# A change to a kernel

A Trainium2 kernel in raw Bass. Each change is traced through the code before it is run; then its result is given, and at the end why.

## The inputs

From the reference program:

~~~python
kernel_name = 'mk_xattn_seq_d1_seqx_r4_4a12cb'
~~~

The reference program's inputs, by name, type and shape:

~~~text
x: float32 [4, 512, 320]
ctx_2048: float32 [4, 512, 512]
fside_Bx4x4_0: float32 [4, 4, 4]
L0_xattn_w_q: float32 [320, 320]
L0_xattn_w_k: float32 [512, 320]
L0_xattn_w_v: float32 [512, 320]
L0_xattn_w_k_ip: float32 [512, 320]
L0_xattn_w_v_ip: float32 [512, 320]
L0_xattn_w_out: float32 [320, 320]
L0_xattn_b_out: float32 [320]
~~~

## The kernel

This version passes the check below. Parts that the changes do not touch are left out, as marked.

~~~python
import concourse.bass as bass
from concourse import mybir
from contextlib import ExitStack
def cross_attention_kernel(
    nc: bass.Bass,
    x: bass.AP,
    x_t: bass.AP,
    ctx_t: bass.AP,
    ctx_ip_t: bass.AP,
    bbox: bass.AP,
    w_q: bass.AP,
    w_k: bass.AP,
# ... lines 13 to 16 left out
    b_out: bass.AP,
    grid: bass.AP,
    eye: bass.AP,
# ... lines 20 to 26 stand in the diff
    B, S, D = x.shape
    C = ctx_t.shape[1]
    H, DH, NIP = 20, D // 20, 8
    T = ctx_t.shape[2] - NIP
    NEG = -10000.0
    GH = 4
    NG = H // GH
    NT = 4
    QT, KT = S // NT, T // NT
    HT = 128 // DH
# ... lines 37 to 44 stand in the diff
    WIDE = STEPS - LEAD + 1
    SCALE = float(DH) ** -0.5
    PLAN = {
        1: ("q", 0), 4: ("k", 0), 8: ("pt", 0), 10: ("mt", 1), 11: ("ips", 1), 12: ("pt", 1),
        13: ("q", 1), 16: ("k", 1), 21: ("oip", 0), 22: ("qk", 2), 26: ("mt", 2), 27: ("ips", 2),
        29: ("oip", 1), 34: ("oip", 2), 36: ("f", 0), 39: ("f", 1), 42: ("mt", 3), 43: ("ips", 3),
        44: ("v", 0), 48: ("v", 1), 52: ("v", 2), 58: ("mt", 4), 59: ("ips", 4), 60: ("v", 3),
        66: ("f", 2), 70: ("f", 3), 74: ("mt", 0), 75: ("ips", 0),
    }
    FIRST = {21: ("ips_first", 0), 36: ("vip", 0)}
    ENDING = {69: ("den", NG - 2), 70: ("num", NG - 2)}
    PIECES = {"q": ND, "k": NC, "qk": NC, "v": NC, "f": ND, "vip": NC}
    NEXT = ("q", "k", "qk", "v")
    LAST = ("pt", "oip", "f")
    BEFORE_MX = [("q", 0), ("k", 0), ("q", 1), ("k", 1), ("qk", 2), ("kip", 0)]
    PROLOGUE = BEFORE_MX + [("v", i) for i in range(NT - 1)] + [("mt", 0), ("v", NT - 1)]
    WARM_UP = 4
    EPILOGUE = [("pt", 0), ("pt", 1)] + [("oip", i) for i in range(ND)]
    PROJ = [("q", 0), ("k", 0), ("q", 1), ("k", 1), ("qk", 2)]
    NP = len(PROJ)
    def plan(has_last, has_next):
        def kept(task):
            if task[0] in NEXT or task in (("mt", 0), ("ips", 0)):
                return has_next
            return has_last or task[0] not in LAST
        kept_tasks = {at: task for at, task in PLAN.items() if kept(task)}
        if not has_last:
            kept_tasks.update(FIRST)
            kept_tasks[29] = kept_tasks.pop(11)
        if not has_next:
            kept_tasks[44] = kept_tasks.pop(66)
            kept_tasks[48] = kept_tasks.pop(70)
            kept_tasks[52] = kept_tasks.pop(59)
            kept_tasks.update(ENDING)
        return kept_tasks
    def by_piece(has_last, has_next):
        return {at + c: (task, c) for at, task in plan(has_last, has_next).items()
                for c in range(PIECES.get(task[0], 1))}
    def by_end(has_last, has_next):
        return {at + PIECES.get(task[0], 1) - 1: task for at, task in plan(has_last, has_next).items()}
    def batch_of(task, b):
        if task[0] in NEXT or task in (("mt", 0), ("ips", 0)):
            return b + 1
        return b - 1 if task[0] in LAST else b
    class Turns:
# ... lines 90 to 94 left out
        def bank(self, task):
            return (self.place[task] + self.odd) % 2
        def uses(self, task):
            return self.half + (self.place[task] + self.odd) // 2
# ... lines 99 to 109 left out
    PRO = Turns(PROLOGUE, 0, 0)
# ... lines 111 to 114 left out
    with ctx:
        def sb(name, shape, dt=fp32):
            return ctx.enter_context(nc.sbuf_tensor(name, shape, dt))
        def pb(name):
            return ctx.enter_context(nc.psum_tensor(name, [128, 512], fp32))
        def sem(name):
            return ctx.enter_context(nc.semaphore(name))
        wq = sb("wq", [128, ND, D])
        wk = sb("wk", [128, NC, D])
        wv = sb("wv", [128, NC, D])
# ... lines 125 to 144 stand in the diff
        den = sb("den", [128, ND, S])
        denc = sb("denc", [128, 2, GH * S // 128])
        oT = sb("oT", [128, ND, S])
        xres = sb("xres", [128, NT, D])
        ob = sb("ob", [128, NT, D])
# ... lines 150 to 158 stand in the diff
        ips = sb("ips", [128, NT, H * NIP])
        ipp = sb("ipp", [128, NT, H * NIP])
        ipmax = sb("ipmax", [128, NT * H])
        ipden = sb("ipden", [128, NT * H])
        pT = sb("pT", [128, 2, S])
        boxes = sb("boxes", [128, B, 4, 4])
        gxy = sb("gxy", [128, NT, 2])
# ... lines 166 to 173 stand in the diff
        st_bank = [pb(f"st_bank{i}") for i in range(2)]
        mx_bank = [pb(f"mx_bank{i}") for i in range(2)]
        pv_bank = [pb(f"pv_bank{i}") for i in range(2)]
        work = [pb(f"work{i}") for i in range(2)]
        wide_bank = st_bank + mx_bank
        tail_bank = mx_bank + st_bank
        x_in, c_in, xres_in = sem("x_in"), sem("c_in"), sem("xres_in")
# ... lines 181 to 192 stand in the diff
        mx_done, mx_read = sem("mx_done"), sem("mx_read")
        m_step, m_parts = sem("m_step"), sem("m_parts")
        m_rows = sem("m_rows")
        st_done, exp_done, pv_done = sem("st_done"), sem("exp_done"), sem("pv_done")
        og_made, og_out = sem("og_made"), sem("og_out")
        placed = [sem(f"placed{t}") for t in range(ND)]
        den_in = [sem("den_in_even"), sem("den_in_odd")]
        den_inv, den_out, normed = sem("den_inv"), sem("den_out"), sem("normed")
        kip_first, kip_step, kip_parts, kip_out, kip_in = (sem("kip_first"), sem("kip_step"),
# ... lines 202 to 209 left out
        picked, tail_inverted, tail_normed, tail_made, tail_f, tail_ob = (
            sem("picked"), sem("tail_inverted"), sem("tail_normed"), sem("tail_made"),
            sem("tail_f"), sem("tail_ob"))
# ... lines 213 to 215 left out
        def _(sp):
            def ready(v):
                if not isinstance(v, int):
# ... lines 219 to 237 stand in the diff
                tile, r = (2 * t + kind, 0) if rows == 128 else (NP - 1, kind * rows)
                stack, width = (qst, S) if kind == 0 else (kst, T)
                stored_parts = ready(16 * (b + 1))
                if units_done is not None:
                    units_done = ready(units_done)
                sp.wait_ge(parts_out[tile], stored_parts)
                if units_done is None:
# ... lines 245 to 263 stand in the diff
                sp.dma_start(og_d[g].rearrange("j c d s -> (j c d) s"), og[:, g % 2]).then_inc(og_out, 16)
            def place_output(b, g, tn=None):
                n = NG * b + g
                t, r = g // 2, (g % 2) * GH * DH
                read = ("oip", t)
                over = g % 2 == 0 and tn is not None and tn.has(read)
                stored_group, uses = ready(16 * (n + 1)), ready(tn.uses(read) + 1) if over else None
# ... lines 271 to 275 left out
            def spread_den(b, g):
# ... lines 277 to 281 left out
                sp.dma_start(den[r:r + GH * DH, t, :],
                             den_d[g].unsqueeze(1).broadcast_to([GH, DH, S])).then_inc(placed[t], 16)
            def load_residual(b):
                if not (isinstance(b, int) and b == 0):
                    sp.wait_ge(stored, 16 * NT * b)
                sp.dma_start(xres[:, :, :], x[b].rearrange("(n p) d -> p n d", p=QT)).then_inc(xres_in, 16)
            def store_output(b, i, tn):
                sp.wait_ge(work_free[tn.bank(("f", i))], tn.uses(("f", i)) + 1)
                sp.dma_start(out[b, i * QT:(i + 1) * QT], ob[:, i]).then_inc(stored, 16)
            def stack_ip_keys():
                sp.wait_ge(kip_parts, 1)
                for t, rows in TILES:
                    sp.dma_start(kip_d[:, 128 * t:128 * t + rows].rearrange("i r m -> r i m"),
# ... lines 295 to 302 stand in the diff
            def lay_blocks(heads):
                sp.wait_ge(vip_out, 16)
                sp.wait_ge(zeroed_p, 3)
# ... lines 306 to 309 left out
            def iteration(b, has_last, has_next):
# ... lines 311 to 317 left out
                if not has_next:
                    spread_den(b - 1, NG - 2)
                if has_last:
# ... lines 321 to 337 stand in the diff
                    store_ip_values(tn)
# ... lines 339 to 343 left out
                if has_next:
# ... lines 345 to 357 left out
                            store_output(b - 1, i, tn)
# ... lines 359 to 365 stand in the diff
                        lay_blocks(range(16, 20))
# ... lines 367 to 376 left out
            sp.dma_start(wq[0:TILES[-1][1], ND - 1, :], w_q[256:D]).then_inc(wq_in, 16)
            load_x(0)
# ... lines 379 to 392 stand in the diff
            fill_stacks(2, 0, None)
            stack_ip_keys()
            for t, rows in TILES:
# ... lines 396 to 402 stand in the diff
                sp.wait_ge(tail_ob, i + 1)
# ... lines 404 to 410 stand in the diff
                other = [t for t in tasks if tn.bank(t) != tn.bank(which)]
                if other:
                    last = max(other, key=lambda t: tn.place[t])
                    pe.wait_ge(work_free[tn.bank(last)], tn.uses(last) + 1)
            def piece(which, c, b, tn):
                kind, i = which
                bank = work[tn.bank(which)]
                uses = tn.uses(which)
# ... lines 419 to 421 left out
                if kind == "q":
                    if i == 0 and c == 0:
                        pe.wait_ge(x_in, 16 * ND * (b + 1))
                    last = nc.tensor.matmul(bank[:, :], wq[:, c, 128 * i:128 * (i + 1)],
                                            xT[:, c, :], start=(c == 0), stop=ends)
                elif kind == "k":
                    if i == 0 and c == 0:
                        pe.wait_ge(c_in, 16 * (b + 1))
                    last = nc.tensor.matmul(bank[:, :], wk[:, c, 128 * i:128 * (i + 1)],
                                            cT[:, c, :], start=(c == 0), stop=ends)
                elif kind == "qk":
# ... lines 433 to 435 left out
                    last = nc.tensor.matmul(bank[64:128, :], wk[:, c, 128 * i:D], cT[:, c, :],
                                            start=(c == 0), stop=ends)
                elif kind == "v":
                    last = nc.tensor.matmul(bank[0:KT, 0:D], cT[:, c, i * KT:(i + 1) * KT], wv[:, c, :],
# ... lines 440 to 455 stand in the diff
                    cols = min(128, H * NIP - 128 * i)
                    for n in range(NT):
                        last = nc.tensor.transpose(bank[0:cols, n * QT:(n + 1) * QT],
                                                   ipp[:, n, 128 * i:128 * i + cols], idf[:, :])
                elif kind == "oip":
# ... lines 461 to 463 left out
                    last = nc.tensor.matmul(bank[0:TILES[i][1], :], vb[:, i, 0:TILES[i][1]], pT[:, i // 2, :],
                                            start=True, stop=True)
                elif kind == "f":
# ... lines 467 to 469 left out
                    last = nc.tensor.matmul(bank[:, 0:D], oT[:, c, i * QT:(i + 1) * QT], wo[:, c, :],
                                            start=(c == 0), stop=ends)
                elif kind in ("den", "num"):
                    pe.wait_ge(og_made, NG * b + i + 1)
                    pe.wait_ge(pick_made, 1)
                    last = nc.tensor.matmul(bank[64:64 + GH * DH, :], pick[:, 1 if kind == "den" else 0, :],
                                            og[:, i % 2, :], start=True, stop=True)
                elif kind == "kip":
                    pe.wait_ge(cip_in, 16)
                    pe.wait_ge(wip_in, 16)
                    for t, rows in TILES:
                        for cc in range(NC):
                            last = nc.tensor.matmul(bank[0:rows, t * B * NIP:(t + 1) * B * NIP],
                                                    wip[:, cc, 128 * t:128 * t + rows], cipT[:, cc, :],
                                                    start=(cc == 0), stop=(cc == NC - 1))
                elif kind == "vip":
                    if c == 0:
                        pe.wait_ge(wip_in, 32)
                    last = nc.tensor.matmul(bank[0:B * NIP, 0:D], cipT[:, c, :], wip[:, c, :],
                                            start=(c == 0), stop=ends)
                if ends:
                    last.then_inc(work_done, 1)
            def task(which, b, tn):
                for c in range(PIECES.get(which[0], 1)):
                    piece(which, c, b, tn)
            def st(b, s, j, wide, first_wide):
                g, kt = s // NT, s % NT
# ... lines 497 to 503 stand in the diff
                    pe.wait_ge(exp_done, i - 3)
# ... lines 505 to 521 stand in the diff
                if kt == 0:
                    pe.wait_ge(values_made, NG * b + g + 1)
# ... lines 524 to 526 left out
                pe.wait_ge(exp_done, UNITS * b + (s + 1) * SLOTS)
                for j in range(GH):
                    last = nc.tensor.matmul(pv_bank[g % 2][32 * j:32 * (j + 1), :], vaug[:, kt, g * GH + j, :],
                                            P[:, s % 2, j, :], start=(kt == 0), stop=(kt == NT - 1))
                last.then_inc(pv_done, 1)
            def iteration(b, has_last, has_next):
                tn = turns(b, has_last, has_next)
                pieces = by_piece(has_last, has_next)
                for s in range(STEPS):
                    wide = not has_next and s >= WIDE
# ... lines 537 to 553 stand in the diff
                                pv(b - 1, STEPS - 1)
# ... lines 555 to 557 left out
            pe.wait_ge(zeroed_v, 1)
# ... lines 559 to 574 left out
            for u in range(NT, LEAD):
                for j in range(SLOTS):
                    mx(0, u, j)
# ... lines 578 to 584 stand in the diff
            pe.wait_ge(og_made, NG * B)
# ... lines 586 to 604 left out
        def _(act):
            def copy_out(dst, src, which, tn):
                nc.scalar.activation(dst, src, ACT.Copy).then_inc(work_free[tn.bank(which)], 1)
            def task(which, b, tn):
# ... lines 609 to 613 left out
                if which in PROJ:
# ... lines 615 to 621 stand in the diff
                    copy_out(vst[:, i, :], bank[0:KT, 0:D], which, tn)
# ... lines 623 to 630 stand in the diff
                    nc.scalar.activation(ips[:, :, i * GH * NIP:(i + 1) * GH * NIP],
                                         bank[:, 0:NT * GH * NIP].rearrange("p (n c) -> p n c", n=NT),
                                         ACT.Copy, scale=SCALE).then_inc(work_free[tn.bank(which)], 1)
                elif kind == "pt":
                    cols = min(128, H * NIP - 128 * i)
# ... lines 636 to 642 stand in the diff
            def exp(b, s, j, wide):
                i = UNITS * b + s * SLOTS + j
# ... lines 645 to 681 left out
            act.dma_start(gxy[:, :, :], grid.rearrange("(n p) c -> p n c", p=QT)).then_inc(box_in, 16)
# ... lines 683 to 685 left out
            for which in PROLOGUE:
                task(which, 0, PRO)
# ... lines 688 to 694 stand in the diff
        def _(dve):
            def task(which, b, tn):
# ... lines 697 to 699 left out
                bank = work[tn.bank(which)]
# ... lines 701 to 718 stand in the diff
                    dve.wait_ge(normed, ND * b + i + 1)
                    nc.vector.tensor_tensor(oT[0:rows, i, :], bank[0:rows, :], num[0:rows, i, :],
                                            ALU.add).then_inc(free, 1)
# ... lines 722 to 733 left out
                elif kind == "num":
                    dve.wait_ge(work_done, tn.done(which))
                    before = ("den", i)
                    dve.wait_ge(work_free[tn.bank(before)], tn.uses(before) + 1)
                    nc.vector.tensor_tensor(num[64:128, i // 2, :], bank[64:128, :], tail_inv[64:128, :],
                                            ALU.mult).then_inc(free, 1)
                elif kind == "kip":
# ... lines 741 to 777 stand in the diff
                    for i in (NT - 2, NT - 1):
                        dve.wait_ge(work_free[tn.bank(("v", i))], tn.uses(("v", i)) + 1)
                if isinstance(b, int) and b == 0:
                    dve.wait_ge(zeroed_p, 4)
                else:
                    dve.wait_ge(pv_done, STEPS * (b - 1) + NT * (g + 1))
# ... lines 784 to 831 left out
                            nc.vector.reciprocal(ipden[:, :], ipden[:, :]).then_inc(ip_inv, 1)
            nc.vector.memset(pT[:, 1, :], 0.0).then_inc(zeroed_v, 1)
            for padded in (xT, wq, wo, oT):
                nc.vector.memset(padded[TILES[-1][1]:128, ND - 1, :], 0.0).then_inc(zeroed_v, 1)
            dve.wait_ge(box_in, 32)
            for e, (corner, axis, op) in enumerate(((0, 0, ALU.is_ge), (1, 1, ALU.is_ge), (2, 0, ALU.is_le), (3, 1, ALU.is_le))):
                for b in range(B):
                    nc.vector.tensor_tensor(
# ... lines 840 to 843 left out
            nc.vector.tensor_tensor(compared[:, 0], compared[:, 0], compared[:, 1], ALU.mult).then_inc(box_step, 1)
# ... lines 845 to 851 left out
            nc.vector.tensor_scalar(mask_rows[:, :, 4:8], inside, 1.0, -NEG, ALU.subtract, ALU.mult).then_inc(mask_made, 1)
            dve.wait_ge(box_step, 4 * B + 4)
            nc.vector.tensor_scalar(mask_rows[:, :, 0:4], anyin[:, :].unsqueeze(2).broadcast_to([128, B * NT, 4]),
                                    NEG, None, ALU.mult).then_inc(mask_made, 1)
# ... lines 856 to 862 stand in the diff
                for j in range(SLOTS):
                    row_max(0, u, j)
            cut_maxima(0, 0)
            for u in range(NT, LEAD):
                for j in range(SLOTS):
                    row_max(0, u, j)
# ... lines 869 to 875 stand in the diff
                q = slice(i * QT, (i + 1) * QT)
                nc.vector.reciprocal(tail_inv[0:rows, q], pv_bank[1][0:rows, q]).then_inc(tail_inverted, 1)
# ... lines 878 to 883 left out
                nc.vector.tensor_tensor(oT[0:rows, ND - 1, q], work[EPI.bank(("oip", ND - 1))][0:rows, q],
                                        tail_num[0:rows, q], ALU.add).then_inc(tail_made, 1)
# ... lines 886 to 888 left out
            rows = GH * DH
# ... lines 890 to 908 left out
            tail_output(2)
# ... lines 910 to 922 stand in the diff
                nc.gpsimd.tensor_tensor(out=num[0:rows, t], in0=num[0:rows, t], in1=den[0:rows, t],
                                        op=ALU.mult).then_inc(normed, 1)
            def add_bias(b):
                pool.wait_ge(xres_in, 16 * (b + 1))
                nc.gpsimd.tensor_tensor(out=xres[:, :, :], in0=xres[:, :, :],
                                        in1=bias[:, :].unsqueeze(1).broadcast_to([128, NT, D]),
                                        op=ALU.add).then_inc(res_made, 1)
            heads = ipp[:, :, :].rearrange("p n (h k) -> p (n h) k", k=NIP)
            def mask_scores(b, tn):
# ... lines 932 to 934 left out
                for n in range(NT):
                    last = nc.gpsimd.tensor_tensor(
# ... lines 937 to 948 left out
            def lay_ip_values(b, tn):
                if isinstance(b, int) and b == 0:
                    pool.wait_ge(vblocks_in, 16 * H)
                if tn.has(("oip", 2)):
                    pool.wait_ge(work_done, tn.done(("oip", 2)))
                nc.gpsimd.tensor_copy(vb[:, :, :], vblocks[:, b, :, :]).then_inc(vb_made, 1)
# ... lines 955 to 970 stand in the diff
                else:
# ... lines 972 to 979 left out
                else:
                    pool.wait_ge(placed[1], 64 * (b + 1) - 32)
# ... lines 982 to 1001 stand in the diff
        'L0_xattn_w_k_ip', 'L0_xattn_w_v_ip', 'L0_xattn_w_out', 'L0_xattn_b_out']
# ... lines 1003 to 1011 left out
        args.append(nc.dram_tensor(name, a.shape, _mybir.dt.from_np(a.dtype), kind="ExternalInput").ap())
# ... lines 1013 to 1021 left out
    width = next(w for w in range(int(seq ** 0.5), seq + 1) if seq % w == 0)
# ... lines 1023 to 1035 left out
~~~

## The check

Each version is built for the chip and then run in the instruction-level simulator with its race detector on. The run must end, and the outputs must be finite and agree with the reference within bounds. A version can fail by a data race, a semaphore race, a deadlock, NaN or inf, wrong values, a read of memory that it has not written, or a refusal by the build. The simulator fills memory that was never written with NaN and refuses most reads of bytes that still belong to an earlier tile. The race detector takes semaphore waits and drains, with what follows from them, as order. Queue order serves between TensorE's matmuls and transposes, except in the row-tile case below; on another engine it does not order a compute instruction's write after an earlier compute instruction's read, whatever the distance. It also counts as data races, when nothing orders them, two engines on one PSUM bank and 32-partition quadrant, reads included; two matmuls from different row tiles of one tiling mode into one bank and quadrant; and two Pool instructions in which different Q7 cores both read or both write the same 16 partitions, the cores being counted from each operand's start partition. A wait on an engine's compute instruction covers its earlier compute instructions. Most reads of SBUF or PSUM bytes last written under another tensor's name are refused, padding included.

## Change 1, to the kernel above

~~~diff
--- before.py
+++ after.py
@@ -20,7 +20,7 @@
     out: bass.AP,
 ):
     fp32 = mybir.dt.float32
-    bf16 = mybir.dt.bfloat16
+    f32r = mybir.dt.float32r
     ALU = mybir.AluOpType
     ACT = mybir.ActivationFunctionType
     AX = mybir.AxisListType
@@ -37,8 +37,11 @@
     NC = C // 128
     TILES = [(t, min(128, D - 128 * t)) for t in range((D + 127) // 128)]
     ND = len(TILES)
-    PAIRS = [(0, 0), (1, 0), (2, 0), (0, 1), (1, 1), (0, 2), (1, 2)]
+    PARTS = 2
+    PAIRS = [(0, 0), (0, 1), (1, 0)]
     SR = DH * len(PAIRS)
+    HALF = 64
+    FILLS = 2 * 2 * len(PAIRS)
     STEPS, SLOTS = NG * NT, GH
     UNITS = STEPS * SLOTS
     LEAD = 6
@@ -125,20 +128,17 @@
         wo = sb("wo", [128, ND, D])
         bias = sb("bias", [128, D])
         idf = sb("idf", [128, 128])
-        idb = sb("idb", [128, 128], bf16)
         pick = sb("pick", [128, 2, GH * DH])
         xT = sb("xT", [128, ND, S])
         cT = sb("cT", [128, NC, T + NIP])
-        parts = sb("parts", [128, NP, 3, S], bf16)
-        resid = sb("resid", [128, 2, S])
-        qst = sb("qst", [128, H, S], bf16)
-        kst = sb("kst", [128, H, T], bf16)
+        parts = sb("parts", [128, NP, PARTS, S])
+        qst = sb("qst", [128, H // 2, S])
+        kst = sb("kst", [128, H // 2, T])
         vst = sb("vst", [KT, NT, D])
         vaug = sb("vaug", [KT, NT, H, 2 * DH])
-        mrow = sb("mrow", [128, GH * NT])
-        mres = sb("mres", [128, GH * NT])
-        mparts = sb("mparts", [128, 3 * GH * NT], bf16)
-        mT = sb("mT", [3 * GH * NT, 128], bf16)
+        mrow = sb("mrow", [128, 2, GH * NT])
+        mparts = sb("mparts", [128, 2, PARTS, GH // 2 * NT])
+        mT = sb("mT", [PARTS * GH * NT, 128])
         P = sb("P", [KT, 2, GH, S])
         og = sb("og", [128, 2, S])
         num = sb("num", [128, ND, S])
@@ -150,9 +150,9 @@
         tail_inv = sb("tail_inv", [128, S])
         tail_num = sb("tail_num", [128, S])
         cipT = sb("cipT", [128, NC, B * NIP])
-        kipr = sb("kipr", [128, ND, B * NIP])
-        kipp = sb("kipp", [128, 3, ND, B * NIP], bf16)
-        kipst = sb("kipst", [SR, H, B * NIP], bf16)
+        kipp = sb("kipp", [128, PARTS, ND, B * NIP])
+        kipst = sb("kipst", [128, H // 2, B * NIP])
+        spare = sb("spare", [1, 1])
         vips = sb("vips", [B * NIP, D])
         vblocks = sb("vblocks", [128, B, ND, 128])
         vb = sb("vb", [128, ND, 128])
@@ -166,8 +166,8 @@
         compared = sb("compared", [128, 4, B * NT * 4])
         anyin = sb("anyin", [128, B * NT])
         mask = sb("mask", [128, B, NT, NIP])
-        parts_d = nc.dram_tensor("parts_scratch", [NP, 3, 128, S], bf16, kind="Internal").ap()
-        kip_d = nc.dram_tensor("kip_scratch", [3, D, B * NIP], bf16, kind="Internal").ap()
+        parts_d = nc.dram_tensor("parts_scratch", [NP, PARTS, 128, S], fp32, kind="Internal").ap()
+        kip_d = nc.dram_tensor("kip_scratch", [PARTS, D, B * NIP], fp32, kind="Internal").ap()
         vip_d = nc.dram_tensor("vip_scratch", [B * NIP, D], fp32, kind="Internal").ap()
         den_d = nc.dram_tensor("den_scratch", [NG, GH, S], fp32, kind="Internal").ap()
         og_d = nc.dram_tensor("og_scratch", [NG, GH, 2, DH, S], fp32, kind="Internal").ap()
@@ -181,12 +181,10 @@
         wq_in, wk_in, wv_in, wo_in = sem("wq_in"), sem("wk_in"), sem("wv_in"), sem("wo_in")
         wip_in, eye_in, box_in, cip_in, bias_in = (sem("wip_in"), sem("eye_in"), sem("box_in"),
                                                    sem("cip_in"), sem("bias_in"))
-        zeroed_v, zeroed_p, idb_made = sem("zeroed_v"), sem("zeroed_p"), sem("idb_made")
+        zeroed_v, zeroed_p = sem("zeroed_v"), sem("zeroed_p")
         work_done = sem("work_done")
         work_free = [sem(f"work_free{i}") for i in range(2)]
         first_part = sem("first_part")
-        parts_made = sem("parts_made")
-        second_part = sem("second_part")
         parts_out = [sem(f"parts_out{i}") for i in range(NP)]
         stacked = [sem(f"stacked{t}") for t in range(ND)]
         values_made = sem("values_made")
@@ -219,19 +217,17 @@
                     sp.lower_val(v)
                 return v
             def after_next(b):
-                if isinstance(b, int):
-                    return b + 2
-                return (b + 2 - b // (B - 2)).with_bounds(min_val=3, max_val=B - 1)
+                return b + 2
             def load_x(b):
                 for t, rows in TILES:
                     sp.dma_start(xT[0:rows, t, :], x_t[b, 128 * t:128 * t + rows]).then_inc(x_in, 16)
             def load_ctx(b):
                 sp.dma_start(cT[:, :, :], ctx_t[b].rearrange("(c p) n -> p c n", p=128)).then_inc(c_in, 16)
-            def store_parts(i, b):
-                cut, read = ready(NP * b + i + 1), ready(16 * 2 * len(PAIRS) * b)
-                sp.wait_ge(parts_made, cut)
-                if not (isinstance(b, int) and b == 0):
-                    sp.wait_ge(stacked[i // 2], read)
+            def store_parts(i, b, tn):
+                which = PROJ[i]
+                sp.wait_ge(work_free[tn.bank(which)], tn.uses(which) + 1)
+                if b > 0:
+                    sp.wait_ge(stacked[i // 2], 16 * FILLS * b)
                 sp.dma_start(parts_d[i].rearrange("i r s -> r i s"), parts[:, i]).then_inc(parts_out[i], 16)
             def fill_stack(kind, t, b, units_done):
                 rows = TILES[t][1]
@@ -245,19 +241,26 @@
                     sp.wait_ge(zeroed_p, 2)
                 else:
                     sp.wait_ge(st_done, units_done)
+                pairs_of_heads = slice(t * HT // 2, (t * HT + rows // DH) // 2)
                 for slot, pair in enumerate(PAIRS):
-                    sp.dma_start(
-                        stack[slot * DH:(slot + 1) * DH, t * HT:t * HT + rows // DH, :],
-                        parts_d[tile, pair[kind], r:r + rows, 0:width].rearrange("(h d) s -> d h s", d=DH),
-                    ).then_inc(stacked[t], 16)
+                    for odd in range(2):
+                        at = odd * HALF + slot * DH
+                        sp.dma_start(
+                            stack[at:at + DH, pairs_of_heads, :],
+                            parts_d[tile, pair[kind], r:r + rows, 0:width].rearrange(
+                                "(h two d) s -> two d h s", two=2, d=DH)[odd],
+                        ).then_inc(stacked[t], 16)
             def fill_stacks(t, b, units_done):
                 fill_stack(0, t, b, units_done)
                 fill_stack(1, t, b, units_done)
             def put_maxima(g, tn):
                 which = ("mt", g)
                 sp.wait_ge(work_free[tn.bank(which)], tn.uses(which) + 1)
-                sp.dma_start(qst[SR:SR + 3, g * GH:(g + 1) * GH, :].rearrange("i h s -> i (h s)"),
-                             mT[:, :]).then_inc(m_rows, 16)
+                rows = PARTS * GH // 2 * NT
+                for odd in range(2):
+                    at = odd * HALF + SR
+                    sp.dma_start(qst[at:at + PARTS, g * GH // 2:(g + 1) * GH // 2, :].rearrange("i h s -> i (h s)"),
+                                 mT[odd * rows:(odd + 1) * rows, :]).then_inc(m_rows, 16)
             def store_group(b, g):
                 n = NG * b + g
                 sp.wait_ge(og_made, n + 1)
@@ -295,8 +298,10 @@
                                  kipp[0:rows, :, t]).then_inc(kip_out, 16)
                 sp.wait_ge(kip_out, 16 * ND)
                 for slot, pair in enumerate(PAIRS):
-                    sp.dma_start(kipst[slot * DH:(slot + 1) * DH, :, :],
-                                 kip_d[pair[1]].rearrange("(h d) m -> d h m", d=DH)).then_inc(kip_in, 16)
+                    for odd in range(2):
+                        at = odd * HALF + slot * DH
+                        sp.dma_start(kipst[at:at + DH, :, :],
+                                     kip_d[pair[1]].rearrange("(h two d) m -> two d h m", two=2, d=DH)[odd]).then_inc(kip_in, 16)
             def store_ip_values(tn):
                 sp.wait_ge(work_free[tn.bank(("vip", 0))], tn.uses(("vip", 0)) + 1)
                 sp.dma_start(vip_d, vips[:, :]).then_inc(vip_out, 16)
@@ -321,17 +326,18 @@
                     spread_den(b - 1, NG - 1)
                     fill_stacks(2, b, UNITS * b)
                 if has_next:
-                    store_parts(0, b + 1)
-                    store_parts(1, b + 1)
+                    store_parts(0, b + 1, tn)
+                    store_parts(1, b + 1, tn)
                 put_maxima(2, tn)
                 store_group(b, 0)
                 place_output(b, 0, tn)
                 if has_next:
                     fill_stacks(0, b + 1, UNITS * b + 8 * SLOTS)
                     for i in range(2, NP):
-                        store_parts(i, b + 1)
+                        store_parts(i, b + 1, tn)
                     sp.wait_ge(work_done, tn.done(("qk", 2)))
-                    load_x(after_next(b))
+                    if after_next(b) < B:
+                        load_x(after_next(b))
                 spread_den(b, 0)
                 put_maxima(3, tn)
                 if not has_last:
@@ -359,7 +365,8 @@
                     put_maxima(0, tn)
                     place_output(b, 3, tn)
                     sp.wait_ge(work_done, tn.done(("v", NT - 1)))
-                    load_ctx(after_next(b))
+                    if after_next(b) < B:
+                        load_ctx(after_next(b))
                     if has_last:
                         store_output(b - 1, NT - 1, tn)
                     if not has_last:
@@ -379,14 +386,14 @@
             load_ctx(0)
             sp.dma_start(cipT[:, :, :], ctx_ip_t.rearrange("(c p) m -> p c m", p=128)).then_inc(cip_in, 16)
             sp.dma_start(idf[:, :], eye).then_inc(eye_in, 16)
-            store_parts(0, 0)
-            store_parts(1, 0)
+            store_parts(0, 0, PRO)
+            store_parts(1, 0, PRO)
             fill_stacks(0, 0, None)
             for i in range(2, NP):
-                store_parts(i, 0)
+                store_parts(i, 0, PRO)
             fill_stacks(1, 0, None)
             put_maxima(0, PRO)
-            sp.wait_ge(m_rows, 16)
+            sp.wait_ge(m_rows, 32)
             load_x(1)
             sp.wait_ge(work_done, PRO.done(("v", NT - 1)))
             load_ctx(1)
@@ -396,7 +403,7 @@
                 sp.dma_start(wo[0:rows, t, :], w_out[128 * t:128 * t + rows]).then_inc(wo_in, 16)
             sp.dma_start(bias[:, :], b_out.unsqueeze(0).broadcast_to([128, D])).then_inc(bias_in, 16)
             iteration(0, False, True)
-            with sp.Fori(1, B - 1) as b:
+            for b in range(1, B - 1):
                 iteration(b, True, True)
             iteration(B - 1, True, False)
             for i in range(NT):
@@ -404,7 +411,7 @@
                 sp.dma_start(out[B - 1, i * QT:(i + 1) * QT], ob[:, i]).then_inc(stored, 16)
             sp.wait_ge(stored, 16 * NT * B)
             for t in range(ND):
-                sp.wait_ge(stacked[t], 16 * 2 * len(PAIRS) * B)
+                sp.wait_ge(stacked[t], 16 * FILLS * B)
         @block.tensor
         def _(pe):
             def taken(tasks, which, tn):
@@ -440,16 +447,17 @@
                                             start=(c == 0), stop=ends)
                 elif kind == "mt":
                     pe.wait_ge(m_parts, NG * b + i + 1)
-                    last = nc.tensor.matmul(bank[0:3 * GH * NT, 0:128], mparts[:, :], idb[:, :], start=True, stop=True)
+                    last = nc.tensor.transpose(bank[0:PARTS * GH * NT, 0:128],
+                                               mparts[:, :, :, :].rearrange("p o i c -> p (o i c)"), idf[:, :])
                 elif kind in ("ips", "ips_first"):
                     if kind == "ips_first":
-                        pe.wait_ge(kip_in, 16 * len(PAIRS))
+                        pe.wait_ge(kip_in, 16 * 2 * len(PAIRS))
                     for n in range(NT):
                         for j in range(GH):
-                            h = i * GH + j
+                            h, at = i * GH + j, j % 2 * HALF
                             last = nc.tensor.matmul(bank[:, (n * GH + j) * NIP:(n * GH + j + 1) * NIP],
-                                                    qst[0:SR, h, n * QT:(n + 1) * QT],
-                                                    kipst[:, h, bass.ds(NIP * b, NIP)],
+                                                    qst[at:at + SR, h // 2, n * QT:(n + 1) * QT].bitcast(f32r),
+                                                    kipst[at:at + SR, h // 2, NIP * b:NIP * (b + 1)].bitcast(f32r),
                                                     start=True, stop=True)
                 elif kind == "pt":
                     pe.wait_ge(ip_probs, b + 1)
@@ -497,7 +505,7 @@
                 h = g * GH + j
                 i = UNITS * b + s * SLOTS + j
                 if kt == 0 and j == 0:
-                    pe.wait_ge(m_rows, 16 * (NG * b + g + 1))
+                    pe.wait_ge(m_rows, 32 * (NG * b + g + 1))
                 if first_wide and j >= 2:
                     pe.wait_ge(mx_read, UNITS * (b + 1))
                 elif wide and not first_wide:
@@ -505,17 +513,21 @@
                 elif not (isinstance(i, int) and i < 2):
                     pe.wait_ge(exp_done, i - 1)
                 bank = wide_bank[j] if wide else st_bank[j % 2]
-                nc.tensor.matmul(bank[0:KT, :], kst[:, h, kt * KT:(kt + 1) * KT], qst[:, h, :],
+                at = j % 2 * HALF
+                nc.tensor.matmul(bank[0:KT, :], kst[at:at + SR + PARTS, h // 2, kt * KT:(kt + 1) * KT].bitcast(f32r),
+                                 qst[at:at + SR + PARTS, h // 2, :].bitcast(f32r),
                                  start=True, stop=True).then_inc(st_done, 1)
             def mx(b, u, j):
                 g, n = u // NT, u % NT
-                h = g * GH + j
+                h = g * GH + (j ^ 1)
                 i = UNITS * b + u * SLOTS + j
                 if n == 0 and j == 0 and g % 2 == 0:
-                    pe.wait_ge(stacked[g // 2], 16 * 2 * len(PAIRS) * (b + 1))
+                    pe.wait_ge(stacked[g // 2], 16 * FILLS * (b + 1))
                 if not (isinstance(i, int) and i < 2):
                     pe.wait_ge(mx_read, i - 1)
-                nc.tensor.matmul(mx_bank[j % 2][:, 0:T], qst[0:SR, h, n * QT:(n + 1) * QT], kst[0:SR, h, :],
+                at = h % 2 * HALF
+                nc.tensor.matmul(mx_bank[j % 2][:, 0:T], qst[at:at + SR, h // 2, n * QT:(n + 1) * QT].bitcast(f32r),
+                                 kst[at:at + SR, h // 2, :].bitcast(f32r),
                                  start=True, stop=True).then_inc(mx_done, 1)
             def pv(b, s):
                 g, kt = s // NT, s % NT
@@ -537,17 +549,19 @@
                     if not has_next and s == STEPS - 1:
                         for which in EPILOGUE[:2]:
                             task(which, b, EPI)
-                    for j in range(SLOTS):
-                        st(b, s, j, wide, wide and s == WIDE)
-                        u = s + LEAD
-                        if u < STEPS:
-                            mx(b, u, j)
-                        elif has_next:
-                            mx(b + 1, u - STEPS, j)
-                        if s * SLOTS + j in pieces:
-                            which, c = pieces[s * SLOTS + j]
-                            piece(which, c, batch_of(which, b), tn)
-                        if j == (3 if wide else 1):
+                    u = s + LEAD
+                    for first in range(0, SLOTS, 2):
+                        for j in (first, first + 1):
+                            st(b, s, j, wide, wide and s == WIDE)
+                            if u < STEPS:
+                                mx(b, u, j)
+                            elif has_next:
+                                mx(b + 1, u - STEPS, j)
+                        for j in (first, first + 1):
+                            if s * SLOTS + j in pieces:
+                                which, c = pieces[s * SLOTS + j]
+                                piece(which, c, batch_of(which, b), tn)
+                        if first == (2 if wide else 0):
                             if s > 0:
                                 pv(b, s - 1)
                             elif has_last:
@@ -578,7 +592,7 @@
                     if u == NT:
                         piece(("v", NT - 1), j, 0, PRO)
             iteration(0, False, True)
-            with pe.Fori(1, B - 1) as b:
+            for b in range(1, B - 1):
                 iteration(b, True, True)
             iteration(B - 1, True, False)
             task(("oip", 1), B - 1, EPI)
@@ -615,7 +629,7 @@
                     n = PROJ.index(which)
                     if not (isinstance(b, int) and b == 0):
                         act.wait_ge(parts_out[n], 16 * b)
-                    nc.scalar.activation(parts[:, n, 0, :], bank[:, :], ACT.Copy).then_inc(first_part, 1)
+                    nc.scalar.activation(parts[:, n, 0, :].bitcast(f32r), bank[:, :], ACT.Copy).then_inc(first_part, 1)
                 elif kind == "v":
                     if i == 0 and not (isinstance(b, int) and b == 0):
                         act.wait_ge(values_made, NG * b)
@@ -623,8 +637,8 @@
                 elif kind == "mt":
                     n = NG * b + i
                     if not (isinstance(n, int) and n == 0):
-                        act.wait_ge(m_rows, 16 * n)
-                    copy_out(mT[:, :], bank[0:3 * GH * NT, 0:128], which, tn)
+                        act.wait_ge(m_rows, 32 * n)
+                    copy_out(mT[:, :], bank[0:PARTS * GH * NT, 0:128], which, tn)
                 elif kind in ("ips", "ips_first"):
                     if not (isinstance(b, int) and b == 0):
                         act.wait_ge(ip_masked, b)
@@ -636,7 +650,7 @@
                     copy_out(pT[0:cols, i, :], bank[0:cols, :], which, tn)
                 elif kind == "kip":
                     for t, rows in TILES:
-                        nc.scalar.activation(kipp[0:rows, 0, t], bank[0:rows, t * B * NIP:(t + 1) * B * NIP],
+                        nc.scalar.activation(kipp[0:rows, 0, t].bitcast(f32r), bank[0:rows, t * B * NIP:(t + 1) * B * NIP],
                                              ACT.Copy).then_inc(kip_first, 1)
                 elif kind == "vip":
                     copy_out(vips[:, :], bank[0:B * NIP, 0:D], which, tn)
@@ -688,7 +702,7 @@
                 if which == ("v", 0):
                     act.dma_start(wip[:, :, :], w_v_ip.rearrange("(c p) d -> p c d", p=128)).then_inc(wip_in, 16)
             iteration(0, False, True)
-            with act.Fori(1, B - 1) as b:
+            for b in range(1, B - 1):
                 iteration(b, True, True)
             iteration(B - 1, True, False)
         @block.vector
@@ -701,18 +715,9 @@
                 free = work_free[tn.bank(which)]
                 if which in PROJ:
                     p = PROJ.index(which)
-                    n = NP * b + p
-                    dve.wait_ge(first_part, n + 1)
-                    if not (isinstance(n, int) and n < 2):
-                        dve.wait_ge(parts_made, n if p == 0 else n - 1)
-                    nc.vector.tensor_tensor(resid[:, p % 2, :], bank[:, :], parts[:, p, 0, :],
+                    dve.wait_ge(first_part, NP * b + p + 1)
+                    nc.vector.tensor_tensor(parts[:, p, 1, :].bitcast(f32r), bank[:, :], parts[:, p, 0, :],
                                             ALU.subtract).then_inc(free, 1)
-                    dve.wait_ge(free, tn.uses(which) + 1)
-                    nc.vector.tensor_copy(parts[:, p, 1, :], resid[:, p % 2, :]).then_inc(second_part, 1)
-                    if tn is PRO and p < 2:
-                        dve.wait_ge(second_part, n + 1)
-                        nc.vector.tensor_tensor(parts[:, p, 2, :], resid[:, p % 2, :], parts[:, p, 1, :],
-                                                ALU.subtract).then_inc(parts_made, 1)
                 elif kind == "oip":
                     rows = TILES[i][1]
                     dve.wait_ge(work_done, tn.done(which))
@@ -741,37 +746,29 @@
                     w = B * NIP
                     dve.wait_ge(kip_first, ND)
                     for t, rows in TILES:
-                        nc.vector.tensor_tensor(kipr[0:rows, t], bank[0:rows, t * w:(t + 1) * w],
-                                                kipp[0:rows, 0, t], ALU.subtract).then_inc(kip_step, 1)
-                    dve.wait_ge(kip_step, ND)
-                    for t, rows in TILES:
-                        nc.vector.tensor_copy(kipp[0:rows, 1, t], kipr[0:rows, t]).then_inc(kip_step, 1)
-                    dve.wait_ge(kip_step, 2 * ND)
-                    for t, rows in TILES:
-                        last = nc.vector.tensor_tensor(kipp[0:rows, 2, t], kipr[0:rows, t], kipp[0:rows, 1, t], ALU.subtract)
+                        last = nc.vector.tensor_tensor(kipp[0:rows, 1, t].bitcast(f32r), bank[0:rows, t * w:(t + 1) * w],
+                                                       kipp[0:rows, 0, t], ALU.subtract)
                         if t < ND - 1:
                             last.then_inc(kip_step, 1)
                     last.then_inc(kip_parts, 1)
                     dve.wait_ge(kip_parts, 1)
-                    nc.vector.memset(kipr[0:1, 0, 0:1], 0.0).then_inc(free, 1)
+                    dve.wait_ge(kip_step, ND - 1)
+                    nc.vector.memset(spare[0:1, 0:1], 0.0).then_inc(free, 1)
             def row_max(b, u, j):
                 n = u % NT
                 i = UNITS * b + u * SLOTS + j
                 dve.wait_ge(mx_done, i + 1)
-                nc.vector.tensor_reduce(mrow[:, j * NT + n:j * NT + n + 1], mx_bank[j % 2][:, 0:T],
+                head = j ^ 1
+                at = (head % 2 * 2 + head // 2) * NT + n
+                nc.vector.tensor_reduce(mrow[:, (NG * b + u // NT) % 2, at:at + 1], mx_bank[j % 2][:, 0:T],
                                         axis=AX.X, op=ALU.max).then_inc(mx_read, 1)
             def cut_maxima(b, g):
                 n = NG * b + g
-                w = GH * NT
+                rows = mrow[:, n % 2, :].rearrange("p (o c) -> p o c", o=2)
                 dve.wait_ge(mx_read, UNITS * b + (g + 1) * NT * SLOTS)
-                nc.vector.tensor_scalar(mparts[:, 0:w], mrow[:, :], -1.0, None, ALU.mult).then_inc(m_step, 1)
-                dve.wait_ge(m_step, 3 * n + 1)
-                nc.vector.scalar_tensor_tensor(out=mres[:, :], in0=mrow[:, :], scalar=-1.0, in1=mparts[:, 0:w],
-                                               op0=ALU.mult, op1=ALU.subtract).then_inc(m_step, 1)
-                dve.wait_ge(m_step, 3 * n + 2)
-                nc.vector.tensor_copy(mparts[:, w:2 * w], mres[:, :]).then_inc(m_step, 1)
-                dve.wait_ge(m_step, 3 * n + 3)
-                nc.vector.tensor_tensor(mparts[:, 2 * w:3 * w], mres[:, :], mparts[:, w:2 * w],
+                nc.vector.tensor_copy(mparts[:, :, 0, :].bitcast(f32r), rows).then_inc(m_step, 1)
+                dve.wait_ge(m_step, n + 1)
+                nc.vector.tensor_tensor(mparts[:, :, 1, :].bitcast(f32r), rows, mparts[:, :, 0, :],
                                         ALU.subtract).then_inc(m_parts, 1)
             def lay_values(b, g, tn):
                 if g == 0:
@@ -856,7 +853,6 @@
             for which in BEFORE_MX:
                 task(which, 0, PRO)
             dve.wait_ge(eye_in, 16)
-            nc.vector.tensor_copy(idb[:, :], idf[:, :]).then_inc(idb_made, 1)
             nc.vector.tensor_copy(pick[:, :, :].rearrange("p c (j d) -> p c j d", j=GH),
                                   idf[:, :].rearrange("p (j c d) -> p c j d", c=2, d=DH)).then_inc(pick_made, 1)
             for u in range(NT):
@@ -869,7 +865,7 @@
             for g in range(NG):
                 lay_values(0, g, PRO)
             iteration(0, False, True)
-            with dve.Fori(1, B - 1) as b:
+            for b in range(1, B - 1):
                 iteration(b, True, True)
             iteration(B - 1, True, False)
             def tail_invert(i):
@@ -910,13 +906,6 @@
             tail_output(3)
         @block.gpsimd
         def _(pool):
-            def cut(p, b, tn):
-                n = NP * b + p
-                pool.wait_ge(second_part, n + 1)
-                if not (isinstance(b, int) and b == 0):
-                    pool.wait_ge(parts_out[p], 16 * b)
-                nc.gpsimd.tensor_tensor(out=parts[:, p, 2, :], in0=resid[:, p % 2, :], in1=parts[:, p, 1, :],
-                                        op=ALU.subtract).then_inc(parts_made, 1)
             def normalise(b, t):
                 rows = TILES[t][1]
                 pool.wait_ge(placed[t], (b + 1) * (64 if t < 2 else 32))
@@ -955,16 +944,8 @@
             def iteration(b, has_last, has_next):
                 tn = turns(b, has_last, has_next)
                 if has_last:
-                    if not has_next:
-                        normalise(b - 1, 2)
-                        add_bias(b - 1)
-                if has_next:
-                    for p in range(NP):
-                        cut(p, b + 1, tn)
-                        if p == 1 and has_last:
-                            normalise(b - 1, 2)
-                        if p == 2 and has_last:
-                            add_bias(b - 1)
+                    normalise(b - 1, 2)
+                    add_bias(b - 1)
                 if has_next:
                     normalise(b, 0)
                     mask_scores(b, tn)
@@ -982,20 +963,17 @@
                     nc.gpsimd.tensor_tensor(out=num[0:GH * DH, 1], in0=num[0:GH * DH, 1], in1=den[0:GH * DH, 1],
                                             op=ALU.mult).then_inc(normed, 1)
                     add_bias(b)
-            pair_of_ones = 1.0 + 0x3F80 / 2.0 ** 23
-            nc.gpsimd.memset(qst[96:128, :, :].rearrange("p h s -> p (h s)").bitcast(fp32), 0.0).then_inc(zeroed_p, 1)
-            nc.gpsimd.memset(kst[96:128, :, :].rearrange("p h s -> p (h s)").bitcast(fp32), pair_of_ones).then_inc(zeroed_p, 1)
+            for at in (32, HALF + 32):
+                nc.gpsimd.memset(kst[at:at + 32, :, :].rearrange("p h s -> p (h s)"), -1.0).then_inc(zeroed_p, 1)
             pool.wait_ge(zeroed_p, 2)
             nc.gpsimd.memset(vblocks[:, :, :, :].rearrange("p b t c -> p (b t c)"), 0.0).then_inc(zeroed_p, 1)
             pool.wait_ge(zeroed_p, 3)
             nc.gpsimd.memset(vaug[:, :, :, :].rearrange("p n h c -> p (n h c)"), 1.0).then_inc(zeroed_p, 1)
             pool.wait_ge(zeroed_p, 4)
-            for p in range(2, NP):
-                cut(p, 0, PRO)
             pool.wait_ge(bias_in, 16)
             pool.wait_ge(mask_made, 2)
             iteration(0, False, True)
-            with pool.Fori(1, B - 1) as b:
+            for b in range(1, B - 1):
                 iteration(b, True, True)
             iteration(B - 1, True, False)
 _INS = ['fside_Bx4x4_0', 'L0_xattn_w_q', 'L0_xattn_w_k', 'L0_xattn_w_v',
~~~

### Trace

1. The diff, hunk by hunk.
- Constants: `PARTS = 2`, three `PAIRS`, `SR = DH * 3`, `HALF = 64`, `FILLS = 12`.
- Buffers: `parts`, `qst`, `kst`, `mparts`, `mT`, `kipp` and `kipst` become fp32; `qst`, `kst`, `kipst` hold two heads per slot; `mrow` gets two copies; `resid`, `mres`, `kipr`, `idb` go; `spare` arrives.
- DRAM scratch: `parts_d`, `kip_d` become fp32 with two parts.
- Semaphores: `idb_made`, `parts_made`, `second_part` go.
- SP: `store_parts` waits on `work_free`; stack fills split by odd and even head; `put_maxima` issues two DMAs; kip fills doubled; counts 16 become 32; loads are guarded; loops unroll in Python.
- PE: `mt` is a transpose; `ips`, `st`, `mx` read half-array operands as f32r; `mx` takes head `j ^ 1`; pieces move behind pairs of `st`/`mx`.
- ACT: f32r outputs, 32-row `mT`.
- DVE: one subtraction per projection, new `row_max` column, shorter `cut_maxima`, shorter kip.
- Pool: `cut` removed, `normalise`/`add_bias` moved, two `kst` memsets.

2. Sizes. `TILES` ends at 256:D, and `HT = 128 // DH` with `H` = 20 and ND = 3 fit D = 320, DH = 16. Then SR = 48, and st uses 50 rows: 0–49 or 64–113. `qst` is 10·512·4 = 20480 bytes per partition, as 20·512·2 was; `kst` is likewise unchanged for equal T. `parts` grows 15360 to 20480 while `resid` gives back 4096. Growth is small.

3. Are all contraction rows written? Rows 0–47 and 64–111 come from `at = odd * HALF + slot * DH`, slots 0 to 2. Rows 48–49 and 112–113 of `qst` come from `put_maxima`. Those of `kst` come from the memsets of 32–63 and 96–127 to -1.0. The fill waits `zeroed_p` 2 before overwriting 32–47, so order is held. Rows 50–63 are read by nobody.

4. Layout of the maxima. `row_max` puts head 3, n = 1 at column (1·2+1)·4+1 = 13, thus o = 1, c = 5. The transpose places part i at row o·16 + i·8 + c. `mT[16:32]` goes to 2 rows × 2 heads × 512, so c = 5 is head pair 1, n = 1. The sign works as max × -1. Head `j ^ 1` agrees between `mx` and `row_max`. Two DMAs of 16 match `32 * (NG * b + g + 1)`.

5. Can `mrow` be overwritten under `cut_maxima`? Copy n % 2 is rewritten by group n+2. For group 1, `mt` sits at slot 10 on PE and waits `m_parts`; group 3's first `mx` is issued at slot 24, and DVE waits `mx_done` for it. That chain orders the overwrite after the cut. `mparts` is rewritten after group 2's maxima, whose `mx` come at slots up to 23, behind the slot-10 transpose. Both close.

6. Do the removed waits leave `parts` open? ACT waits `parts_out[n]` at 16·b before part 0; DVE waits `first_part` before part 1, so it inherits that. `store_parts` waits `work_free[...] >= uses + 1`, which DVE's subtraction increments. The chain covers both parts. For kip, `kip_parts` comes on the last subtraction, which covers the earlier two.

7. Row tiles of `st` and `mx`. A contraction of 48 or 50 rows starting at 0 or 64 occupies the lower or upper 64-row tile. The narrow `st` sends even j, tile 0, to `st_bank[0]`, and odd j, tile 64, to `st_bank[1]`. `mx` with j = 0 uses head 1, tile 64, in `mx_bank[0]`; j = 1 uses tile 0 in `mx_bank[1]`. Each bank sees one row tile. When wide, `st` j = 2 (tile 0) enters `mx_bank[0]` after `pe.wait_ge(mx_read, UNITS * (b + 1))`, so a DVE read stands between. Closed by that line.

8. Row tiles of `ips`. Does the same separation hold there? `bank = work[tn.bank(which)]` is one bank for the whole task, and `PIECES.get(..., 1)` makes it one piece. Loop at n = 0: j = 0 reads `qst[0:48]` into columns 0–7; j = 1 reads `qst[64:112]` into columns 8–15; j = 2 returns to rows 0–47, columns 16–23; and so on to n = 3, j = 3, columns 120–127. All outputs cover the same 128 partitions, hence all four quadrants of one bank. No wait stands inside the `for n` / `for j` loops; the only wait of that branch precedes them, and the increment comes only on the last matmul. Consecutive matmuls therefore come from row tiles 0 and 64 of one 64-row mode into one bank and quadrant.

9. Does queue order save step 8? The Trainium skill's PSUM page says different row tiles may not access one bank at the same time and that software must synchronise them; disjoint columns of a bank still collide. The check's rule says queue order serves TensorE except across row tiles. In the older code every `ips` matmul read rows 0–111, one full row tile, so the pattern is new. This path is met in the first iteration, at `("ips_first", 0)` or `("ips", 1)`, on any schedule.

10. Remaining places. The Pool memsets write disjoint partitions. The `mt` transpose has fp32 input, identity and output in at most 128 columns. `after_next(b) < B` keeps loads in range, and the last `stacked` wait of 16·12·B matches 2 kinds × 3 slots × 2 halves. Whether the builder wants f32r producers rounded for DMA-written stacks is something the Trainium skill does not say; no printed line shows a refusal.

11. Weighing. Buffers, counts and layouts close. The riskiest place is the `ips` loop, where `at = j % 2 * HALF` alternates row tiles into one work bank with nothing between. That should be reported as a data race on PSUM in the first iteration, ahead of any value comparison. A refusal over f32r operands is the lesser alternative.

Verdict before the run: it fails with a data race (chance of passing: 8 in 100).

### Result

The version failed with a data race.

~~~text
PsumBankConflict: PSUM bank conflict (core 0): PE WRITE(work0) and the earlier PE WRITE(work0) both use PSUM bank 6, partitions 0-31, and nothing orders them: the earlier instruction is PE instruction #154 and engine PE is only synchronized with PE instructions through #147. PSUM collision: two Tensor Engine matmuls from different row tiles (stationary operands at SBUF partitions 0 and 64, tiling mode 64x128) write the same PSUM bank quadrant (partitions 0-127 and 0-127) without ordering. The PE array runs different row tiles of one tiling mode concurrently; on trn2 this is NRT error 1004 (PSUM_COLLISION) at 4 or more fp32 columns per matmul and silently wrong sums at 1-2 columns.
Prior Instruction I-900 :  PE Matmult wait:S[kip_in]>=96 out=[dt.float32@work0_set:[[512, 128], [1, 8]]] in=[dt.float32r@kipst_set:[[320, 48], [1, 8]], dt.float32r@qst_set:[[5120, 48], [1, 128]]] start_tensor_calc=True stop_tensor_calc=True tile_size=(64, 128) tile_position=(0, 0) 
Current Instruction I-901 :  PE Matmult out=[dt.float32@work0_set+8:[[512, 128], [1, 8]]] in=[dt.float32r@kipst_set+20480:[[320, 48], [1, 8]], dt.float32r@qst_set+327680:[[5120, 48], [1, 128]]] start_tensor_calc=True stop_tensor_calc=True tile_size=(64, 128) tile_position=(64, 0) 
~~~

## Trying a fix

Steps 8 and 9 found this fault. I-900 and I-901 are j = 0 and j = 1 at n = 0, with `at` 0 and 64, both writing work0. A repair must complete one parity before the other begins, through a semaphore, since queue order does not serve here.

~~~diff
--- before.py
+++ after.py
@@ -192,4 +192,5 @@
         m_step, m_parts = sem("m_step"), sem("m_parts")
         m_rows = sem("m_rows")
+        ips_even = [sem(f"ips_even{g}") for g in range(NG)]
         st_done, exp_done, pv_done = sem("st_done"), sem("exp_done"), sem("pv_done")
         og_made, og_out = sem("og_made"), sem("og_out")
@@ -453,11 +454,15 @@
                     if kind == "ips_first":
                         pe.wait_ge(kip_in, 16 * 2 * len(PAIRS))
-                    for n in range(NT):
-                        for j in range(GH):
-                            h, at = i * GH + j, j % 2 * HALF
-                            last = nc.tensor.matmul(bank[:, (n * GH + j) * NIP:(n * GH + j + 1) * NIP],
-                                                    qst[at:at + SR, h // 2, n * QT:(n + 1) * QT].bitcast(f32r),
-                                                    kipst[at:at + SR, h // 2, NIP * b:NIP * (b + 1)].bitcast(f32r),
-                                                    start=True, stop=True)
+                    for odd in range(2):
+                        if odd:
+                            last.then_inc(ips_even[i], 1)
+                            pe.wait_ge(ips_even[i], b + 1)
+                        for n in range(NT):
+                            for j in range(odd, GH, 2):
+                                h, at = i * GH + j, odd * HALF
+                                last = nc.tensor.matmul(bank[:, (n * GH + j) * NIP:(n * GH + j + 1) * NIP],
+                                                        qst[at:at + SR, h // 2, n * QT:(n + 1) * QT].bitcast(f32r),
+                                                        kipst[at:at + SR, h // 2, NIP * b:NIP * (b + 1)].bitcast(f32r),
+                                                        start=True, stop=True)
                 elif kind == "pt":
                     pe.wait_ge(ip_probs, b + 1)
~~~

The eight even-head matmuls share row tile 0, and the wait on their last one precedes all odd heads. Each group has its own semaphore because the first iteration runs `("ips", 2)` at 27 before `("ips", 1)` at 29; each group runs once per batch, so `b + 1` fits. Columns, operands and the final `work_done` increment stay. The wait needs only earlier PE work. The main risk is a later fault that the first one hid. Chance of passing: 79 in 100.

The patched version passed the check.

The run confirms the cure in the simulator: the even heads of an `ips` task complete before its odd heads begin, and nothing printed later fails. The patched version was not run on a chip. The order added keeps the two row tiles apart in the shared work bank and costs five semaphores. The try's sentence that a repair must complete one parity before the other begins, through a semaphore, is stricter than the rule: a semaphore wait or a drain at every change of row tile, or a separate bank for each parity, would also keep it. Half-array f32r operands and two heads per slot stay. No other printed place needs the same mend.

## Why change 1 failed

The deciding rule is in the message and on the Trainium skill's PSUM page: different row tiles of one tiling mode may not write one bank and quadrant at the same time, and software must keep them apart; disjoint columns do not help.

Before the change `SR` was 112, so each `ips` matmul took a full row tile and queue order served.

A chip would be harmed: these matmuls write 8 columns each, within the range for error 1004.

The trace in hindsight. Steps 8 and 9 decided it and hold. The run met the path at `ips_first`, slot 21, one of the two places that step 9 names. Step 10's doubt about f32r operands is settled as far as the build goes, since the failing version ran. Step 7's reading of `st` and `mx` fits the patched version, which keeps both.

To carry over. When a change splits a contraction across partition halves, list for each PSUM bank the start partitions of the operands of the matmuls that write it. Two matmuls from different row tiles of one tiling mode that write one bank and quadrant need an order between them that comes from a semaphore wait or a drain, even at disjoint columns.
